# A change to a kernel

A Trainium2 kernel in raw Bass. Each change is traced through the code before it is run; then its result is given, and at the end why.

## The inputs

From the reference program:

~~~python
kernel_name = 'mk_gps_d2_gnn_r32_a1d1ba'
~~~

The reference program's inputs, by name, type and shape:

~~~text
x: float32 [3125, 256]
src: int32 [50000]
dst: int32 [50000]
edge_attr_3: float32 [50000, 3]
L0_gnn_W: float32 [256, 256]
L0_gnn_a_src: float32 [8, 32]
L0_gnn_a_dst: float32 [8, 32]
L0_gnn_edge_W: float32 [256, 3]
L0_gnn_edge_b: float32 [256]
L0_gnn_bias: float32 [256]
L0_mix_wq: float32 [256, 256]
L0_mix_wk: float32 [256, 256]
L0_mix_wv: float32 [256, 256]
L0_mix_wo: float32 [256, 256]
L0_mix_bo: float32 [256]
L0_mix_ln_k_g: float32 [64]
L0_mix_ln_k_b: float32 [64]
L0_mix_ln_v_g: float32 [64]
L0_mix_ln_v_b: float32 [64]
L0_ffn_gate_w: float32 [256, 8]
L0_ffn_gate_b: float32 [8]
L0_ffn_w1: float32 [8, 256, 1024]
L0_ffn_b1: float32 [8, 1024]
L0_ffn_w2: float32 [8, 1024, 256]
L0_ffn_b2: float32 [8, 256]
L1_gnn_W1: float32 [256, 512]
L1_gnn_att_src1: float32 [4, 128]
L1_gnn_att_dst1: float32 [4, 128]
L1_gnn_b1: float32 [512]
L1_gnn_W2: float32 [512, 256]
L1_gnn_att_src2: float32 [1, 256]
L1_gnn_att_dst2: float32 [1, 256]
L1_gnn_b2: float32 [256]
L1_mix_W_qkv: float32 [256, 384]
L1_mix_W_out: float32 [128, 256]
L1_mix_b_out: float32 [256]
L1_ffn_router_w: float32 [32, 256]
L1_ffn_router_b: float32 [32]
L1_ffn_W1: float32 [32, 256, 64]
L1_ffn_b1: float32 [32, 64]
L1_ffn_W2: float32 [32, 64, 256]
L1_ffn_b2: float32 [32, 256]
~~~

## The kernel

This version passes the check below. Parts that the changes do not touch are left out, as marked.

~~~python
from contextlib import ExitStack
import concourse.bass as bass
from concourse import mybir
F32 = mybir.dt.float32
BF16 = mybir.dt.bfloat16
I32 = mybir.dt.int32
FP8 = mybir.dt.float8e4
ALU = mybir.AluOpType
ACT = mybir.ActivationFunctionType
AX = mybir.AxisListType.X
P = 128
N = 3125
D = 256
E = 50000
# ... lines 15 to 18 left out
EB = 256
NB = -(-E // EB)
W = NB + NT - 1
SUB = EB // P
WS = W * SUB
# ... lines 24 to 28 left out
H0, DH0 = 8, 32
MH, MD = 4, 64
# ... lines 31 to 37 left out
WSP = 448
C0, C1, C2 = 16, 32, 112
ROW0 = H0 * (DH0 + 1)
# ... lines 41 to 43 left out
EARLY = {H1: 56, 1: 52}
STAGED_BLOCKS = [b for b in range(NB) if b % 10 in (2, 5, 8)]
RING = 37
AT_SLOT, AT_COUNT = 32, 64
KQ = 5
EARLY0 = 26
HELD_AT = 5120
PEN_AT = {H0: 9900, H1: 10300, 1: 3100}
class Program:
    def __init__(self, nc, stack):
        self.nc, self.stack, self.used = nc, stack, []
    def sbuf(self, name, shape, dt=F32):
        return self.stack.enter_context(self.nc.sbuf_tensor(name, shape, dt))
    def dram(self, name, shape, dt=F32):
        return self.nc.dram_tensor(name, shape, dt, kind="Internal").ap()
class Stage:
    def __init__(self, prog, name):
        self.prog, self.nc, self.name = prog, prog.nc, name
# ... lines 62 to 64 left out
    def sem(self, name):
        s = self.nc.alloc_semaphore(f"{self.name}_{name}")
        self.sems.append(s)
        return s
    def sem_sw(self, name):
        return self.nc.alloc_semaphore(f"{self.name}_{name}")
    def sbuf(self, name, shape, dt=F32):
        return self.stack.enter_context(self.nc.sbuf_tensor(f"{self.name}_{name}", shape, dt))
    def psum(self, name, shape, dt=F32):
# ... lines 74 to 89 left out
        self.prog.used = self.sems
# ... lines 91 to 99 left out
    return engine.bass.Fori(first, last, engines=[engine.engine], head_slot={engine.engine: 0})
class Steps:
    def __init__(self, engine, sem):
        self.engine, self.sem, self.n = engine, sem, 0
# ... lines 104 to 115 left out
    part = slice(c * U, (c + 1) * U)
# ... lines 117 to 128 left out
    part = slice(c * U, (c + 1) * U)
# ... lines 130 to 133 left out
    part = slice(c * U, (c + 1) * U)
# ... lines 135 to 139 left out
def items_project_l0(prog, K, A):
    with Stage(prog, "items") as st:
# ... lines 142 to 154 left out
        count = st.sbuf("count", [P, NT - 1])
# ... lines 156 to 198 left out
        s_xn, s_across, s_xt, s_h, s_hout, s_adout, s_one, s_table = (
# ... lines 200 to 206 left out
        s_count = st.sem("count")
        s_total = st.sem("total")
        s_gather = st.sem_sw("gather")
        s_rows = st.sem("rows")
# ... lines 211 to 221 left out
        block = st.block()
# ... lines 223 to 293 left out
        def _(pool):
# ... lines 295 to 308 left out
            for c in range(WC):
                at = [bass.IndirectOffsetOnAxis(ap=b_col[:, c, a:a + 1], axis=0) for a in range(3)]
# ... lines 311 to 318 left out
            def step(ins):
                n[0] += 1
                ins.then_inc(s_dve, 1)
                dve.wait_ge(s_dve, n[0])
# ... lines 323 to 424 left out
def order_edges(prog, K, A):
    SLOTS = NB * EB
    L = SLOTS // P
    dst = A["dst"].rearrange("b e -> (b e)")
    with Stage(prog, "order") as st:
        here = K.xn[:, 0:2, :].rearrange("p t d -> p (t d)")[:, 0:L].bitcast(I32)
        after = K.xn[:, 2:4, :].rearrange("p t d -> p (t d)")[:, 0:L].bitcast(I32)
# ... lines 432 to 441 left out
        hot = st.sbuf("hot", [P, P])
        count = st.sbuf("count", [P, P])
# ... lines 444 to 447 left out
        pairs = K.arena_a[:, 0:2 * L].bitcast(I32).rearrange("p (j a) -> p j a", a=2)
# ... lines 449 to 455 left out
        s_hot, s_mm, s_used, s_rank, s_step, s_split = (st.sem(n) for n in ("hot", "mm", "used", "rank", "step", "split"))
        block = st.block()
# ... lines 458 to 468 left out
        def _(pool):
# ... lines 470 to 476 left out
            with pool.If(unsorted > 0):
                pool.wait_ge(s_copy, 48)
                for turn, (pi, ai, po, ao) in enumerate(((A["pair"], A["attr_rows"], K.pair_a, K.attr_a),
# ... lines 480 to 484 left out
                    with pool.Fori(0, L) as b:
                        pool.wait_ge(s_used, 2 * L * turn + L + b + 1)
                        pool.nop(nofuse=True)
                        pool.dma_start(pair[:, :], pi[bass.ds(b * P, P), :]).then_inc(s_read, 16)
                        pool.dma_start(attr[:, :], ai[bass.ds(b * P, P), :]).then_inc(s_load, 16)
# ... lines 490 to 492 left out
                        at = bass.IndirectOffsetOnAxis(ap=rank[:, 0:1], axis=0)
                        pool.indirect_dma_start(po, at, pair[:, :], None).then_inc(s_sent, 16)
                        pool.indirect_dma_start(ao, at, attr[:, :], None).then_inc(s_sent, 16)
                        pool.wait_ge(s_sent, 32 * (L * turn + b + 1))
                        pool.nop(nofuse=True).then_inc(s_step, 1)
                pool.dma_start(pairs, K.pair_b.rearrange("(p j) a -> p j a", p=P)).then_inc(s_load, 16)
# ... lines 499 to 508 left out
        def _(pe):
# ... lines 510 to 514 left out
            with pe.If(unsorted > 0):
                with pe.Fori(0, 4 * L) as b:
                    pe.wait_ge(s_hot, b + 1)
# ... lines 518 to 521 left out
        def _(dve):
            dve.wait_ge(s_in, 64)
            dve.tensor_tensor(falls, here, after, ALU.is_gt).then_inc(s_dve, 1)
# ... lines 525 to 530 left out
            with dve.If(unsorted > 0):
                def one_hot(turn, b, n):
# ... lines 533 to 540 left out
                    dve.tensor_scalar(hot[:, :], digit_id[:, :], digit[:, 0:1], None, ALU.is_equal).then_inc(s_hot, 1)
                    dve.wait_ge(s_mm, n + 1)
                dve.sem_inc(s_used, 1)
# ... lines 544 to 570 left out
                for a in range(2):
                    dve.tensor_copy(planes[:, a, :].bitcast(I32), pairs[:, :, a]).then_inc(s_split, 1)
# ... lines 573 to 576 left out
def early_terms(K):
    n = 2 * SUB * H0
    fits = (WSP - WS) // (2 * SUB) + (K.al.shape[1] - WSP * H0) // n
    far = NT * 2 * D
    return K.al[:, WS * H0:WS * H0 + fits * n], K.arena_a[:, far:far + (EARLY0 - fits) * n]
# ... lines 582 to 584 left out
def linear_attention_l0(prog, K, A):
    with Stage(prog, "mix0") as st:
        GS, QR = 2 * SUB, 3
        kv = K.arena_a[:, 0:NT * 2 * D].rearrange("p (t d) -> p t d", t=NT)
        flat = K.xn[:, :, :].rearrange("p t d -> p (t d)")
        square = flat[:, 0:U * 2 * D].rearrange("p (t d) -> p t d", t=U)
        rows = flat[:, U * 2 * D:U * 2 * D + QR * GS * (ROW0 + H0)].rearrange("p (q k r) -> p q k r", q=QR, k=GS)
        terms = [home.rearrange("p (g k h) -> p g k h", k=GS, h=H0) for home in early_terms(K)]
# ... lines 593 to 598 left out
        groups = U * 2 * MH
        gsum = st.sbuf("gsum", [P, groups])
        gmean = st.sbuf("gmean", [P, groups])
        gsq = st.sbuf("gsq", [P, groups])
        gstd = st.sbuf("gstd", [P, groups])
        grstd = st.sbuf("grstd", [P, groups])
# ... lines 605 to 608 left out
        by_head = [part[:, :, :, 0:DH0] for part in near_h]
        feats = K.tab0[:, :, :].rearrange("p t (h r) -> p t h r", h=H0)[:, :, :, 0:DH0]
        home = NT * 3 * (D + H0) // 2
        temps = [flat[:, n * U * D:(n + 1) * U * D] for n in range(2)] + [K.arena_a[:, home + n * U * D:home + (n + 1) * U * D] for n in range(2)]
# ... lines 613 to 616 left out
        part_is = st.sbuf("part_is", [R, 3])
        rest = st.sbuf("rest", [P, NT, H0])
        HB = NB // 2
        block_i = flat[0:HB, 0:2 * EB].rearrange("p (c e) -> p c e", c=2)
        block_f = flat[0:HB, 2 * EB:4 * EB].rearrange("p (c e) -> p c e", c=2)
# ... lines 622 to 628 stand in the diff
        ps_m = st.psum("ps_m", [P, 2, 512])
        s_gath, gathered = K.gath, list(K.gathered)
        s_kept = [st.sem(f"kept{q}") for q in range(QR)]
        s_w, s_kv, s_kvout, s_dve, s_cen, s_sq, s_var, s_std, s_norm = (
            st.sem(n) for n in ("w", "kv", "kvout", "dve", "cen", "sq", "var", "std", "norm"))
# ... lines 634 to 637 left out
        block = st.block()
        @block.sync
        def _(sp):
            sp.dma_start(block_i.bitcast(I32), K.src_s.rearrange("(c p) e -> p c e", c=2)).then_inc(s_block, 16)
# ... lines 642 to 647 left out
            sp.dma_start(wot[:, :, :], A["m0_wot"].rearrange("(k p) n -> p k n", p=P)).then_inc(s_w, 16)
            sp.dma_start(wq[:, :, :], A["m0_wq"].rearrange("(k p) n -> p k n", p=P)).then_inc(s_w, 16)
            sp.dma_start(enc_w[:, :], A["g0_enc"]).then_inc(s_encw, 16)
            load_rows(sp, s_bias, bias[:, 0, :], A["g0_b"])
            load_rows(sp, s_bias, bias[:, 1, :], A["m0_bo"])
# ... lines 653 to 659 stand in the diff
                sp.wait_ge(s_kept[q], 32 * len(range(q, EARLY0, QR)))
        @block.gpsimd
# ... lines 662 to 674 stand in the diff
            for c in range(2):
                for k in range(SUB):
                    ins = pe.transpose(ps_m[:, 0, (c * SUB + k) * HB:(c * SUB + k + 1) * HB], block_f[:, c, k * P:(k + 1) * P], K.ident[0:HB, 0:HB])
            ins.then_inc(s_cols, 1)
            pe.wait_ge(s_wkv, 16 * 2)
# ... lines 680 to 706 left out
        def _(act):
            def tile_out(t):
                act.wait_ge(s_kv, t + 1)
                act.activation(kv[:, t, :], ps_kv[:, t % 4, :], ACT.Copy).then_inc(s_kvout, 1)
# ... lines 711 to 719 left out
            def middle(u):
                act.wait_ge(s_rest, u + 1)
                act.activation(by_head[1][:, u * U:(u + 1) * U], temps[u % 4], ACT.Copy).then_inc(s_round, 1)
            def low(u):
                act.wait_ge(s_lower, u + 1)
                act.activation(by_head[2][:, u * U:(u + 1) * U], temps[u % 4], ACT.Copy).then_inc(s_low, 1)
            act.wait_ge(s_c, 1)
            for u in range(NT // U):
                t = slice(u * U, (u + 1) * U)
                act.activation(by_head[0][:, t], feats[:, t], ACT.Copy).then_inc(s_round, 1)
# ... lines 730 to 732 left out
            middle(4)
            for u in range(1, 5):
                low(u)
        @block.vector
        def _(dve):
# ... lines 738 to 743 stand in the diff
            step(dve.tensor_tensor(index[far], index[far], ahead[far], ALU.subtract))
            dve.tensor_scalar(K.window[AT_COUNT:AT_COUNT + 32, :], index[AT_COUNT:AT_COUNT + 32], 1.0, None, ALU.add)
            step(dve.tensor_scalar(laps[far], index[far], float(RING), None, ALU.is_ge))
# ... lines 747 to 755 stand in the diff
            for c in range(NT // U):
                part = kv[:, c * U:(c + 1) * U, :].rearrange("p t (g d) -> p (t g) d", d=MD)
                view = kv[:, c * U:(c + 1) * U, :].rearrange("p t (a h d) -> p t a h d", a=2, h=MH)
                dve.wait_ge(s_kvout, (c + 1) * U)
                step(dve.tensor_reduce(gsum[:, :], part, AX, ALU.add))
                step(dve.tensor_scalar(gmean[:, :], gsum[:, :], 1.0 / MD, None, ALU.mult))
                dve.tensor_tensor(part, part, gmean[:, :].unsqueeze(2).broadcast_to([P, groups, MD]), ALU.subtract).then_inc(s_cen, 1)
# ... lines 763 to 770 left out
                step(dve.tensor_tensor(part, part, grstd[:, :].unsqueeze(2).broadcast_to([P, groups, MD]), ALU.mult))
# ... lines 772 to 784 left out
            dve.tensor_copy(kvo[:, :, :], ps_m[:, :, 0:D]).then_inc(s_kvos, 1)
# ... lines 786 to 803 left out
            split3(step, [near_h[c][:, :, :, DH0] for c in range(3)], K.att_n[:, :, H0:2 * H0], [rest[:, :, :]] * 2)
# ... lines 805 to 815 left out
        for q in range(QR):
            K.gathered[q] += 16 * GS * len(range(q, EARLY0, QR))
def edge_scores_l0(prog, K, A):
    H, C = H0, C0
    with Stage(prog, "score0") as st:
        G, Q, U2, QR = 2, 5, 2, 6
        GS = G * SUB
        R = ENC_ROWS
# ... lines 824 to 832 stand in the diff
        rows = K.arena_b[:, 0:QR * GS * (ROW0 + H)].rearrange("p (q k r) -> p q k r", q=QR, k=GS)
        ps_en = st.psum("ps_en", [P, U2, 512])
# ... lines 835 to 850 stand in the diff
        block = st.block()
        @block.sync
        def _(sp):
            def load(g):
                q = g % Q
                if g >= Q:
                    sp.wait_ge(s_hot, g - Q + 1)
                    sp.wait_ge(s_en, G * (g - Q + 1))
                planes = K.edge_rows[g:g + 1, :].rearrange("g (m a e) -> g m a e", m=G, a=2)[:, :, 0, :]
                sp.dma_start(rel[:, q, :].rearrange("p (m e) -> p m e", m=G),
                             planes.partition_broadcast(P).rearrange("p g m e -> p (g m) e")).then_inc(s_load[q], 16)
                sp.dma_start(attr[:, q, :], bass.AP(tensor=K.attr_parts.tensor, offset=g * (G * EB), ap=[[0, 3], [W * EB, R // 3], [1, G * EB]])).then_inc(s_load[q], 16)
# ... lines 863 to 870 stand in the diff
            for g in range(groups):
                for n in range(due(g), due(g + 1)):
# ... lines 873 to 880 stand in the diff
            st.clear_stale(pool)
# ... lines 882 to 892 stand in the diff
            pe.wait_ge(s_one, 1)
            with aligned(pe, 0, turns) as i:
                for q in range(Q):
                    g = i * Q + q
                    pe.wait_ge(s_hot, g + 1)
                    for m in range(G):
                        w = g * G + m
                        window = pe.value_load(K.window[0:1, bass.ds(w, 1)], min_val=0, max_val=NT - 1)
                        edges = [slice(m * EB + s * P, m * EB + (s + 1) * P) for s in range(SUB)]
                        pe.wait_ge(s_prod, w + 1)
                        for s in range(SUB):
                            ins = pe.matmul(ps_en[:, m, s * D:(s + 1) * D], lhsT=attr[:, q, edges[s]], rhs=K.enc_rows[:, :], start=True, stop=True)
                        ins.then_inc(s_en, 1)
                        for s in range(SUB):
                            for c in range(3):
                                ins = pe.matmul(ps_hd[:, m, s, 0:D + H], lhsT=hot[:, q, edges[s]],
                                                rhs=near[:, window, c, :], start=(c == 0), stop=(c == 2))
                        ins.then_inc(s_hd, 1)
        @block.scalar
        def _(act):
            def encode(i, q):
                for m in range(G):
                    w = (i * Q + q) * G + m
# ... lines 916 to 931 stand in the diff
                g = i * Q + q
                dve.wait_ge(s_load[q], 32 * (i + 1))
                dve.wait_ge(s_hd, G * g + G)
                dve.tensor_scalar(hot[:, q, :], rel[:, q, :], K.iota_part[:, 0:1], None, ALU.is_equal).then_inc(s_hot, 1)
            def scores(i, q, m):
                w = (i * Q + q) * G + m
# ... lines 938 to 947 stand in the diff
                    if q + 2 < Q:
                        one_hot(i, q + 2)
                    elif not tail:
# ... lines 951 to 956 stand in the diff
            one_hot(0, 0)
            one_hot(0, 1)
# ... lines 959 to 971 stand in the diff
            view = K.al[:, 0:WSP * H].rearrange("p (c j h) -> p j c h", c=C, h=H)
            dve.memset(turned[:, J - spare_rows:, C - 1, :] if J >= spare_rows else turned[:, :, C - spare_rows // J:, :], -BIG)
            for j in range(J):
                n = -(-(WS - j) // J)
                ins = dve.scalar_tensor_tensor(turned[:, j, 0:n, :], view[:, j, 0:n, :], NEG_SLOPE, view[:, j, 0:n, :], ALU.mult, ALU.max)
            ins.then_inc(s_fin, 1)
            dve.wait_ge(s_fin, 2)
        for q in range(QR):
            K.gathered[q] += 16 * GS * len(range(q, late, QR))
def gather_rows(pool, K, column, table, rows, units, s_free):
    Q = rows.shape[1]
    for n, unit in enumerate(units):
# ... lines 984 to 986 left out
        for s in range(SUB):
            pool.indirect_dma_start(rows[:, q, s, :], None, table,
                                    bass.IndirectOffsetOnAxis(ap=column[:, unit * SUB + s:unit * SUB + s + 1], axis=0)).then_inc(K.gath[q], 16)
def store_rows(queue, K, kept, first, rows, count, s_free):
    Q = rows.shape[1]
    for n in range(count):
        q = n % Q
        queue.wait_ge(K.gath[q], K.gathered[q] + 16 * SUB * (n // Q + 1))
        queue.dma_start(kept[(first + n) * EB:(first + n + 1) * EB, :].rearrange("(s p) r -> p s r", p=P),
                        rows[:, q, :, :]).then_inc(s_free[q], 16)
    for q in range(Q):
        queue.wait_ge(s_free[q], 16 * len(range(q, count, Q)))
# ... lines 999 to 1001 left out
def edge_scores_l1(prog, K, name, H, C, RW, table, kept, A):
    with Stage(prog, name) as st:
        G, Q, QL = 2, 5, 10
        GS = G * SUB
        T3 = NT + 3
        TN = NT + 1
        al = K.al[:, 0:WS * H].rearrange("p (s h) -> p s h", h=H)
        flat = K.xn[:, :, :].rearrange("p t d -> p (t d)")
        hot_bits = st.sbuf("hot", [P, QL, G * EB], BF16)
        hot = hot_bits[:, :, :].bitcast(FP8).rearrange("p q (m a e) -> p q m a e", m=G, a=2)
        spare = K.arena_a[:, K.arena_a.shape[1] - WS * T3 // 2:] if H == 1 else K.arena_b[:, 0:WS * T3 // 2]
        pick = spare.bitcast(BF16).rearrange("p (k n) -> p k n", n=T3)
        at = WS * H1
        cols = 3 * TN if H == 1 else H * T3
        prod = flat[:, at:at + Q * GS * cols].rearrange("p (q k n) -> p q k n", q=Q, k=GS)
# ... lines 1017 to 1030 left out
        s_terms, s_turn, s_near, s_mm, s_prod, s_red, s_fin = (
            st.sem(n) for n in ("terms", "turn", "near", "mm", "prod", "red", "fin"))
# ... lines 1033 to 1035 left out
        L = WSP // C * P
# ... lines 1037 to 1042 left out
        block = st.block()
        @block.sync
        def _(sp):
# ... lines 1046 to 1048 left out
            with aligned(sp, 0, turns) as i:
                for q in range(QL):
                    g = i * QL + q
                    sp.wait_ge(s_mm, g + 1)
                    sp.dma_start(hot_bits[:, q, :], K.hots[bass.ds(g * P, P), :]).then_inc(s_load[q], 16)
# ... lines 1054 to 1066 left out
        def _(pe):
            pe.sem_inc(s_mm, QL)
# ... lines 1069 to 1076 left out
            for g in range(W // G):
                    q = g % QL
                    pe.wait_ge(s_load[q], 16 * (g // QL + 1))
                    pe.wait_ge(s_prod, g + 1)
# ... lines 1081 to 1172 left out
def segment_softmax(prog, K, name, H, C, keep_max=None, RW=0, table=None, kept=None, A=None):
    J = WSP // C
    R, L = C * H, J * P
    G = 4 if J % 4 == 0 else 2
    with Stage(prog, name) as st:
        al = K.al[:, 0:WSP * H].rearrange("p (s h) -> p s h", h=H)
# ... lines 1179 to 1197 left out
        early, late = (EARLY[H], len(staged) - EARLY[H]) if table is not None else (0, 0)
# ... lines 1199 to 1209 left out
        block = st.block()
# ... lines 1211 to 1295 left out
        def _(dve):
            n = [0]
            def step(ins):
                n[0] += 1
                ins.then_inc(s_step, 1)
                dve.wait_ge(s_step, n[0])
# ... lines 1302 to 1306 left out
            for d, (out, reset, data, last) in enumerate(((run[:, :], pen_p, score[:, :], L - 1),
# ... lines 1308 to 1315 left out
                flat = [ends_row[:, d, a, :, :].rearrange("p h c -> p (h c)")[:, order] for a in range(2)]
# ... lines 1317 to 1333 left out
def aggregate(prog, K, name, H, RW, table, kept, acc, extra):
    X = extra.shape[2]
    B = 1 if RW <= 512 else 2
    part = -(-(RW + X) // B)
    with Stage(prog, name) as st:
        U2, QH, J = 4, 5, J1
        QS, QD = 3, 7
        size = SUB * B * part
        HALF = 1 if B > 1 else SUB
        al = K.al[:, 0:WS * H].rearrange("p (s h) -> p s h", h=H)
# ... lines 1344 to 1348 left out
        hot = st.sbuf("hot", [P, QH, SUB, P])
        ps = st.psum("ps", [P, U2, B, 512])
        s_gath, gathered = K.gath, list(K.gathered)
        s_rows = [st.sem(f"rows{q}") for q in range(QS)]
        s_ready, s_act, s_sum, s_acc, s_pad, s_one, s_away = (st.sem(n) for n in ("ready", "act", "sum", "acc", "pad", "one", "away"))
        by_act = HALF == SUB
        AHEAD = 3
        if by_act:
            away = st.sbuf("away", [P, 2, SUB, P])
            one = st.sbuf("one", [P, 1])
        direct = [w for w in range(W) if w not in STAGED]
        rows, landed = {}, {}
# ... lines 1361 to 1367 left out
        block = st.block()
# ... lines 1369 to 1387 left out
        def _(act):
# ... lines 1389 to 1400 left out
            for w in range(W):
# ... lines 1402 to 1405 left out
                if HALF < SUB:
                    for h in range(H):
                        cols = rows[w][:, 1, h * (RW // H):(h + 1) * (RW // H)]
# ... lines 1409 to 1426 left out
        def _(dve):
            def message(i, j):
# ... lines 1429 to 1432 left out
                sem, at, per_turn = landed[j]
# ... lines 1434 to 1437 left out
            def add(i, j):
                w = i * J + j
                window = dve.value_load(K.window[0:1, bass.ds(w, 1)], min_val=0, max_val=NT - 1)
# ... lines 1441 to 1461 left out
def aggregate_blocks(prog, K, table, kept, acc, extra):
    RW, X = D + 1, extra.shape[2]
    QM, QH, U2, QS, LEAD, AHEAD, J = 5, 5, 4, 4, 6, 3, J1
    with Stage(prog, "sum_h1") as st:
        al = K.al[:, 0:WS].rearrange("p (s h) -> p s h", h=1)
        home = NT * acc.shape[2]
        home += home % 2
        ring = K.wide[:, home:home + RING * SUB * RW].rearrange("p (q s r) -> p q s r", q=RING, s=SUB)
        at = WSP * 3
        message_rows = K.al[:, at:at + QM * SUB * (RW + X)].rearrange("p (q s r) -> p q s r", q=QM, s=SUB)
        hot = st.sbuf("hot", [P, QH, SUB, P])
        away = st.sbuf("away", [P, 2, SUB, P])
        one = st.sbuf("one", [P, 1])
        ps = st.psum("ps", [P, U2, 512])
        s_gath, gathered = K.gath, list(K.gathered)
        QG = len(s_gath)
        s_rows = [st.sem(f"rows{q}") for q in range(QS)]
        s_block, s_ready, s_act, s_sum, s_acc, s_one, s_away = (st.sem(n) for n in ("block", "ready", "act", "sum", "acc", "one", "away"))
# ... lines 1480 to 1487 left out
        block = st.block()
        @block.sync
        def _(sp):
            n = 0
            for b in range(NB):
                while n < len(STAGED_BLOCKS) and STAGED_BLOCKS[n] <= b + LEAD:
                    at = STAGED_BLOCKS[n]
                    if at >= RING:
                        sp.wait_ge(s_ready, free_after(at))
                    sp.dma_start(ring[:, at % RING, :, :], kept[n * EB:(n + 1) * EB, :].rearrange("(s p) r -> p s r", p=P)).then_inc(s_rows[n % QS], 16)
                    n += 1
                sp.wait_ge(*landed[b])
                sp.sem_inc(s_block, 1)
        @block.gpsimd
        def _(pool):
            st.clear_stale(pool)
            for n, b in enumerate(direct):
                if b >= RING:
                    pool.wait_ge(s_ready, free_after(b))
                if n >= QG:
                    pool.wait_ge(s_gath[n % QG], gathered[n % QG] + 16 * SUB * (n // QG))
                for k in range(SUB):
                    pool.indirect_dma_start(ring[:, b % RING, k, :], None, table,
                                            bass.IndirectOffsetOnAxis(ap=K.src_block[:, b * SUB + k:b * SUB + k + 1], axis=0)).then_inc(s_gath[n % QG], 16)
        @block.scalar
        def _(act):
            def one_hot(w):
# ... lines 1515 to 1520 left out
                act.activation(hot[:, w % QH, :, :], away[:, w % 2, :, :], ACT.Relu, bias=one[:, 0:1], scale=-1.0).then_inc(s_act, 1)
            act.wait_ge(s_one, 1)
            for w in range(AHEAD):
                one_hot(w)
            for w in range(W):
# ... lines 1526 to 1529 left out
                act.activation(message_rows[:, w % QM, :, RW:RW + X], extra[:, w * SUB:(w + 1) * SUB, :], ACT.Copy).then_inc(s_act, 1)
# ... lines 1531 to 1542 left out
        def _(dve):
            def message(i, j):
                w = i * J + j
                slot = dve.value_load(K.window[AT_SLOT:AT_SLOT + 1, bass.ds(w, 1)], min_val=0, max_val=RING - 1)
                count = dve.value_load(K.window[AT_COUNT:AT_COUNT + 1, bass.ds(w, 1)], min_val=1, max_val=NB)
                dve.wait_ge(s_block, count)
                dve.tensor_tensor(message_rows[:, j % QM, :, 0:RW], ring[:, slot, :, :],
                                  al[:, bass.ds(w * SUB, SUB), :].broadcast_to([P, SUB, RW]), ALU.mult).then_inc(s_ready, 1)
            def add(i, j):
                w = i * J + j
                window = dve.value_load(K.window[0:1, bass.ds(w, 1)], min_val=0, max_val=NT - 1)
                dve.wait_ge(s_sum, w + 1)
                dve.wait_ge(s_acc, w + 1)
                dve.tensor_tensor(acc[:, window, :], acc[:, window, :], ps[:, j % U2, 0:RW + X], ALU.add).then_inc(s_acc, 1)
            dve.memset(one[:, :], 1.0).then_inc(s_one, 1)
# ... lines 1558 to 1572 left out
def aggregate_l0(prog, K):
    H, acc = H0, K.acc0
    R = DH0 + 1
    with Stage(prog, "sum0") as st:
        Q, U2, J = 10, 4, 20
        AHEAD = 4
        al = K.al[:, 0:WS * H].rearrange("p (s h) -> p s h", h=H)
        rows = K.xn[:, :, :].rearrange("p t d -> p (t d)")[:, 0:Q * SUB * ROW0].rearrange("p (q s r) -> p q s r", q=Q, s=SUB)
# ... lines 1581 to 1583 left out
        hot = st.sbuf("hot", [P, Q, SUB, P])
        away = st.sbuf("away", [P, 2, SUB, P])
        one = st.sbuf("one", [P, 1])
        ps = st.psum("ps", [P, U2, 512])
        s_zero = st.sem("zero")
        s_rows = [st.sem(f"rows{q}") for q in range(Q)]
        s_one, s_away, s_hot, s_hot2, s_msg0, s_msg1, s_sum, s_acc = (st.sem(n) for n in ("one", "away", "hot", "hot2", "msg0", "msg1", "sum", "acc"))
        turns = W // J
        block = st.block()
        @block.sync
        def _(sp):
# ... lines 1595 to 1602 stand in the diff
            def distance(i, n):
                w, d = i * J + by_act[n], i * NA + n
                act.wait_ge(s_hot, d + 1)
                for s in range(SUB):
                    ins = act.activation(away[:, n % 2, s, :], K.iota_row[:, :], ACT.Abs, bias=K.rel_col[:, bass.ds(w * SUB + s, 1)], scale=-1.0)
                ins.then_inc(s_away, 1)
            def one_hot(i, n):
# ... lines 1610 to 1613 left out
                act.activation(hot[:, j % Q, :, :], away[:, n % 2, :, :], ACT.Relu, bias=one[:, 0:1], scale=-1.0).then_inc(s_hot, 1)
            act.sem_inc(s_hot, 2)
            act.wait_ge(s_one, 1)
# ... lines 1617 to 1626 left out
        def _(pool):
            st.clear_stale(pool)
            with aligned(pool, 0, turns) as i:
                for j in range(J):
                    w, q = i * J + j, j % Q
                    pool.wait_ge(s_rows[q], 16 * (i * (J // Q) + j // Q + 1))
# ... lines 1633 to 1637 left out
        def _(pe):
            pe.sem_inc(s_sum, Q)
            with aligned(pe, 0, turns) as i:
                for j in range(J):
                    w, q, u = i * J + j, j % Q, j % U2
                    if j in made:
                        pe.wait_ge(s_hot, i * len(by_act) + made[j] + 3)
                    else:
                        pe.wait_ge(s_hot2, i * len(by_dve) + by_dve.index(j) + 1)
# ... lines 1647 to 1653 left out
        def _(dve):
            def message(i, j):
                w, q = i * J + j, j % Q
                dve.wait_ge(s_rows[q], 16 * (i * (J // Q) + j // Q + 1))
# ... lines 1658 to 1665 left out
            def add(i, j):
                w, u = i * J + j, j % U2
                window = dve.value_load(K.window[0:1, bass.ds(w, 1)], min_val=0, max_val=NT - 1)
                dve.wait_ge(s_sum, w + 1 + Q)
                dve.wait_ge(s_acc, w + U2)
                dve.tensor_tensor(acc[:, window, :], acc[:, window, :], ps[:, u, 0:ROW0], ALU.add).then_inc(s_acc, 1)
            dve.sem_inc(s_acc, U2)
            dve.memset(one[:, :], 1.0).then_inc(s_one, 1)
# ... lines 1674 to 1690 left out
def first_best(dve, step, logits, bias, code, EX, tmp, best, hot, pick):
    shape = [P, NT, EX]
# ... lines 1693 to 1706 left out
def finish_route_l0(prog, K, A):
    FAR = 1.0e6
    with Stage(prog, "route0") as st:
# ... lines 1710 to 1719 left out
        logits, tmp, hot, before, placed = (st.sbuf(n, [P, NT, E0]) for n in ("logits", "tmp", "hot", "before", "placed"))
# ... lines 1721 to 1725 left out
        s_joined, s_var, s_std, s_rstd, s_xn, s_turn, s_xt = (st.sem(n) for n in ("joined", "var", "std", "rstd", "xn", "turn", "xt"))
        ps_c = st.psum("ps_c", [P, 2, 512])
        s_w, s_const, s_logits, s_dve, s_hot, s_count = (st.sem(n) for n in ("w", "const", "logits", "dve", "hot", "count"))
# ... lines 1729 to 1731 left out
        block = st.block()
# ... lines 1733 to 1755 left out
        def _(pe):
# ... lines 1757 to 1774 left out
            flat = hot[:, :, :].rearrange("p t e -> p (t e)")
# ... lines 1776 to 1789 left out
            def step(ins):
                n[0] += 1
                ins.then_inc(s_dve, 1)
                dve.wait_ge(s_dve, n[0])
# ... lines 1794 to 1832 left out
def experts_l0(prog, K, A):
    FC = F0 // P
    M = -(-CAP // P)
    size = [min(P, CAP - m * P) for m in range(M)]
    with Stage(prog, "moe0") as st:
        a = K.arena_a
        w1, w2 = expert_weights_l0(K)
        at = 4 * F0 + 2 * FC * D
        rows = [a[:, at + e * M * D:at + (e + 1) * M * D].rearrange("p (m d) -> p m d", m=M) for e in range(2)]
# ... lines 1842 to 1849 left out
        T3, QR, LAG = NT + 3, 8, 3
# ... lines 1851 to 1854 left out
        hot = hot_bits.bitcast(FP8)
        groups = W // 2
# ... lines 1857 to 1859 left out
        s_pick, s_picks, s_hot = st.sem("pick"), st.sem_sw("picks"), st.sem("hot")
# ... lines 1861 to 1864 left out
        block = st.block()
# ... lines 1866 to 1962 left out
def join_project_l1(prog, K, A):
# ... lines 1964 to 1966 left out
    with Stage(prog, "join0") as st:
# ... lines 1968 to 1984 left out
        s_w, s_wa, s_dve, s_one, s_mul, s_scaled, s_var, s_std, s_rstd = (
            st.sem(n) for n in ("w", "wa", "dve", "one", "mul", "scaled", "var", "std", "rstd"))
        s_xn, s_turn, s_xt, s_h, s_a, s_row, s_att = (st.sem(n) for n in ("xn", "turn", "xt", "h", "a", "row", "att"))
        block = st.block()
# ... lines 1989 to 2111 left out
def linear_attention_l1(prog, K, A):
    KD = LH * LD
    with Stage(prog, "mix1") as st:
# ... lines 2115 to 2117 left out
        RW = H1 * (DH1 + 1)
# ... lines 2119 to 2123 left out
        G = -(-N // 512)
# ... lines 2125 to 2137 left out
        block = st.block()
# ... lines 2139 to 2222 left out
def self_weights(dve, act_exp, step, K, acc_den, kept, has, H, t):
    own, m, top, f1, f2, u, den = (t[n] for n in ("own", "m", "top", "f1", "f2", "u", "den"))
    shape = [P, NT, H]
# ... lines 2226 to 2242 left out
def middle_l1(prog, K, A):
    R = DH1 + 1
    HW = H1 * DH1
    with Stage(prog, "mid1") as st:
# ... lines 2247 to 2262 left out
        s_one, s_weights = st.sem("one"), st.sem("weights")
        h2 = K.tab2
        block = st.block()
# ... lines 2266 to 2338 left out
            def step(ins):
                n[0] += 1
                ins.then_inc(s_dve, 1)
                dve.wait_ge(s_dve, n[0])
# ... lines 2343 to 2362 left out
def finish_route_l1(prog, K, A):
    with Stage(prog, "route1") as st:
# ... lines 2365 to 2369 left out
        shape = [P, NT, E1]
# ... lines 2371 to 2377 left out
        logits, tmp, hot, total = (K.al[:, k * WIDE:(k + 1) * WIDE].rearrange("p (t e) -> p t e", e=E1) for k in range(4))
        upto, before, placed = (K.arena_b[:, k * WIDE:(k + 1) * WIDE].rearrange("p (t e) -> p t e", e=E1) for k in range(3))
# ... lines 2380 to 2383 left out
        which = st.sbuf("which", [P, T1])
# ... lines 2385 to 2389 left out
        s_w, s_const, s_logits, s_dve, s_hot, s_count, s_slot = (st.sem(n) for n in ("w", "const", "logits", "dve", "hot", "count", "slot"))
        s_sent = st.sem_sw("sent")
        halves = ((0, 512), (512, WIDE))
        block = st.block()
# ... lines 2394 to 2411 left out
        def _(pe):
# ... lines 2413 to 2429 left out
            flat = hot.rearrange("p t e -> p (t e)")
# ... lines 2431 to 2492 left out
def experts_l1(prog, K, A):
    with Stage(prog, "moe1") as st:
        Q, U2 = 4, 2
        sizes = {"rows": D, "w": 2 * F1 + D, "xs_t": 2 * P, "h_t": P, "y": D}
        at, tile = 0, {}
# ... lines 2498 to 2500 left out
        rows, w, xs_t, h_t, y = tile.values()
# ... lines 2502 to 2506 left out
        s_b, s_one, s_t, s_xt, s_h, s_ht, s_y, s_yb = (st.sem(n) for n in ("b", "one", "t", "xt", "h", "ht", "y", "yb"))
        turns = T1 // Q
        block = st.block()
# ... lines 2510 to 2560 left out
        def _(act):
# ... lines 2562 to 2569 left out
            def turn(i, tail=False):
                for q in range(Q):
# ... lines 2572 to 2579 left out
                    act.activation(h_t[0:F1, q, :], ps_h[0:F1, q % U2, 0:P], ACT.Relu, bias=b1[:, bass.ds(expert, 1)]).then_inc(s_ht, 1)
# ... lines 2581 to 2584 left out
        def _(dve):
# ... lines 2586 to 2606 left out
            dve.sem_inc(s_xt, U2)
            dve.sem_inc(s_yb, U2)
            dve.memset(h_t[F1:F1 + 1, :, :], 1.0).then_inc(s_one, 1)
# ... lines 2610 to 2617 left out
        def _(pool):
            st.clear_stale(pool)
            with pool.Fori(0, turns) as i:
                for q in range(Q):
# ... lines 2622 to 2624 left out
                    pool.dma_start(K.y_slots1[bass.ds(j * P, P), :], y[:, q, :]).then_inc(s_out[q], 16)
            for q in range(Q):
                pool.wait_ge(s_out[q], 16 * turns)
def combine_l1(prog, K, out):
    with Stage(prog, "join1") as st:
# ... lines 2630 to 2632 left out
        block = st.block()
        @block.gpsimd
        def _(pool):
            st.clear_stale(pool)
            for t in range(NT):
                pool.indirect_dma_start(y[:, t, :], None, K.y_slots1, bass.IndirectOffsetOnAxis(ap=K.slot_to[:, t:t + 1], axis=0)).then_inc(s_y[t // U], 16)
# ... lines 2639 to 2663 left out
    for H, C, RW, table, kept, acc in ((H1, C1, H1 * (DH1 + 1), K.table1, K.kept1, K.acc1),
                                       (1, C2, D + 1, K.table2, K.kept2, K.acc2)):
# ... lines 2666 to 2679 left out
def build(nc, A, out):
    with ExitStack() as stack:
        prog = Program(nc, stack)
        K = Keep()
        K.x = prog.sbuf("x", [P, NT, D])
        K.wide = prog.sbuf("wide", [P, NT * 526 + NT * D + 2 * NPAD])
        K.arena_a = K.wide[:, 0:NT * 526]
        K.xn = K.wide[:, NT * 526:NT * (526 + D)].rearrange("p (t d) -> p t d", t=NT)
        K.xn_t = K.wide[:, NT * (526 + D):].rearrange("p (k n) -> p k n", k=2)
        K.ident = prog.sbuf("ident", [P, P])
        K.iota_row = prog.sbuf("iota_row", [P, P])
        K.iota_part = prog.sbuf("iota_part", [P, 1])
        K.eps = prog.sbuf("eps", [P, 1])
        K.enc_rows = prog.sbuf("enc_rows", [ENC_ROWS, D], BF16)
        K.src_col = prog.sbuf("src_col", [P, WS], I32)
        K.rel_col = prog.sbuf("rel_col", [P, WS])
        K.last_col = prog.sbuf("last_col", [P, WS])
        K.hi_col = prog.sbuf("hi_col", [P, WS], BF16)
        K.window = prog.sbuf("window", [P, W], I32)
        K.src_block = prog.sbuf("src_block", [P, NB * SUB], I32)
        K.src_s = prog.dram("src_s", [NB, EB], I32)
        K.dst_s = prog.dram("dst_s", [NB, EB], I32)
        K.attr_s = prog.dram("attr_s", [3 * NB, EB])
        K.pair_a, K.pair_b = (prog.dram(f"pair_{n}", [NB * EB, 2], I32) for n in "ab")
        K.attr_a, K.attr_b = (prog.dram(f"attr_{n}", [NB * EB, 3]) for n in "ab")
        K.slots1 = prog.dram("slots1", [T1 * P, D])
        K.y_slots1 = prog.dram("y_slots1", [T1 * P, D])
        K.expert_at = prog.sbuf("expert_at", [P, T1], I32)
        K.slots = prog.dram("slots", [E0 * CAP, D])
        K.key_flat = prog.dram("key_flat", [WS * P + 2])
        K.attr_parts = prog.dram("attr_parts", [ENC_ROWS // 3, W * EB], BF16)
# ... lines 2711 to 2717 stand in the diff
        K.al = prog.sbuf("al", [P, WSP * (2 * H1 + 1)])
        K.slot_to = prog.sbuf("slot_to", [P, NT], I32)
        K.slot_from = prog.sbuf("slot_from", [P, NT], I32)
        K.gate = prog.sbuf("gate", [P, NT])
        K.y_slots = prog.dram("y_slots", [E0 * CAP, D])
        K.table1 = prog.dram("table1", [NPAD, H1 * (DH1 + 1)])
        K.table2 = prog.dram("table2", [NPAD, D + 1])
        K.hots = prog.dram("hots", [W // 2 * P, 2 * EB], BF16)
        K.picks = prog.dram("picks", [P, WS * (NT + 3)], BF16)
        K.kept1 = prog.dram("kept1", [len(STAGED) * EB, H1 * (DH1 + 1)])
        K.kept2 = prog.dram("kept2", [len(STAGED_BLOCKS) * EB, D + 1])
        width = H1 * (DH1 + 1) + H1 + 1
        K.acc1 = K.arena_a[:, 0:NT * (width + width % 2)].rearrange("p (t c) -> p t c", t=NT)
        K.acc2 = K.arena_a[:, 0:NT * (D + 3)].rearrange("p (t c) -> p t c", t=NT)
        K.tab2 = K.arena_b[:, 0:NT * (D + 1)].rearrange("p (t c) -> p t c", t=NT)
        K.att_n = prog.sbuf("att_n", [P, NT, 2 * H0])
        K.mix = prog.sbuf("mix", [P, 2, D])
        K.gath = [nc.alloc_semaphore(f"gath{q}") for q in range(8)]
        K.gathered = [0] * 8
# ... lines 2737 to 2784 left out
~~~

## The check

Each version is built for the chip and then run in the instruction-level simulator with its race detector on. The run must end, and the outputs must be finite and agree with the reference within bounds. A version can fail by a data race, a semaphore race, a deadlock, NaN or inf, wrong values, a read of memory that it has not written, or a refusal by the build. The simulator fills memory that was never written with NaN and refuses most reads of bytes that still belong to an earlier tile. The race detector takes semaphore waits and drains, with what follows from them, as order. Queue order serves between TensorE's matmuls and transposes, except in the row-tile case below; on another engine it does not order a compute instruction's write after an earlier compute instruction's read, whatever the distance. It also counts as data races, when nothing orders them, two engines on one PSUM bank and 32-partition quadrant, reads included; two matmuls from different row tiles of one tiling mode into one bank and quadrant; and two Pool instructions in which different Q7 cores both read or both write the same 16 partitions, the cores being counted from each operand's start partition. A wait on an engine's compute instruction covers its earlier compute instructions. Most reads of SBUF or PSUM bytes last written under another tensor's name are refused, padding included.

## Change 1, to the kernel above

~~~diff
--- before.py
+++ after.py
@@ -622,7 +622,7 @@
         ahead = flat[:, 4 * EB:4 * EB + W]
         index = flat[:, 5 * EB:5 * EB + W]
         laps = flat[:, 6 * EB:6 * EB + W]
-        s_block, s_index, s_cast, s_cols = (st.sem(n) for n in ("block", "index", "cast", "cols"))
+        s_block, s_index, s_cast, s_cols, s_listed = (st.sem(n) for n in ("block", "index", "cast", "cols", "listed"))
         s_encw, s_round, s_rest, s_lower, s_low = (st.sem(n) for n in ("encw", "round", "rest", "lower", "low"))
         ps_kv = st.psum("ps_kv", [P, 4, 512])
         ps_c = st.psum("ps_c", [P, 2, 512])
@@ -653,7 +653,7 @@
             for g in range(EARLY0):
                 q = g % QR
                 sp.wait_ge(s_gath[q], gathered[q] + 16 * GS * (g // QR + 1))
-                sp.dma_start(K.edge_h0[g * GS * P:(g + 1) * GS * P, :].rearrange("(k p) r -> p k r", p=P),
+                sp.dma_start(K.edge_h0[EB + g * GS * P:EB + (g + 1) * GS * P, :].rearrange("(k p) r -> p k r", p=P),
                              rows[:, q, :, 0:ROW0]).then_inc(s_kept[q], 16)
                 sp.dma_start(terms[0][:, g, :, :] if g < half else terms[1][:, g - half, :, :], rows[:, q, :, ROW0:ROW0 + H0]).then_inc(s_kept[q], 16)
             for q in range(QR):
@@ -662,13 +662,14 @@
         def _(pool):
             st.clear_stale(pool)
             pool.iota(index, [[1, W]], base=0, channel_multiplier=0, allow_small_or_imprecise_dtypes=True).then_inc(s_index, 1)
+            pool.wait_ge(s_listed, 1)
             for g in range(EARLY0):
                 q = g % QR
                 if g >= QR:
                     pool.wait_ge(s_kept[q], 32 * (g // QR))
                 for k in range(GS):
                     pool.indirect_dma_start(rows[:, q, k, :], None, K.table0[:, :],
-                                            bass.IndirectOffsetOnAxis(ap=K.src_col[:, g * GS + k:g * GS + k + 1], axis=0)).then_inc(s_gath[q], 16)
+                                            bass.IndirectOffsetOnAxis(ap=K.src_block[:, g * GS + k:g * GS + k + 1], axis=0)).then_inc(s_gath[q], 16)
         @block.tensor
         def _(pe):
             pe.wait_ge(s_cast, 1)
@@ -738,6 +739,9 @@
             step = Steps(dve, s_dve)
             dve.wait_ge(s_block, 16)
             dve.tensor_copy(block_f, block_i.bitcast(I32)).then_inc(s_cast, 1)
+            dve.wait_ge(s_cols, 1)
+            dve.tensor_copy(K.src_block[:, :].rearrange("e (c p k) -> e c p k", c=2, k=SUB),
+                            ps_m[:, 0, 0:NB * SUB].rearrange("e (c k p) -> e c p k", c=2, k=SUB)).then_inc(s_listed, 1)
             dve.wait_ge(s_index, 1)
             far = slice(0, P)
             step(dve.tensor_copy(ahead[far], K.window[far, :]))
@@ -747,9 +751,6 @@
             for lap in range(2, (NB - 1) // RING + 1):
                 step(dve.scalar_tensor_tensor(laps[far], index[far], float(lap * RING), laps[far], ALU.is_ge, ALU.add))
             step(dve.scalar_tensor_tensor(K.window[AT_SLOT:AT_SLOT + 32, :], laps[AT_SLOT:AT_SLOT + 32], -float(RING), index[AT_SLOT:AT_SLOT + 32], ALU.mult, ALU.add))
-            dve.wait_ge(s_cols, 1)
-            step(dve.tensor_copy(K.src_block[:, :].rearrange("e (c p k) -> e c p k", c=2, k=SUB),
-                                 ps_m[:, 0, 0:NB * SUB].rearrange("e (c k p) -> e c p k", c=2, k=SUB)))
             dve.wait_ge(s_w, 16 * 6)
             dve.wait_ge(s_bias, 32)
             step(dve.tensor_tensor(bias[:, 0, :], bias[:, 0, :], bias[:, 1, :], ALU.add))
@@ -824,9 +825,12 @@
         al = K.al[:, 0:WS * H].rearrange("p (s h) -> p s h", h=H)
         near = near_parts(K)[0]
         flat = K.xn[:, :, :].rearrange("p t d -> p (t d)")
-        al2 = flat[:, 0:WS * H].rearrange("p (s h) -> p s h", h=H)
-        enc = flat[:, WS * H:WS * H + U2 * SUB * ROW0].rearrange("p (u n) -> p u n", u=U2)
-        prod = flat[:, WS * H + U2 * SUB * ROW0:WS * H + 2 * U2 * SUB * ROW0].rearrange("p (u n) -> p u n", u=U2)
+        at = (1 + NB) * SUB * H
+        of_block = flat[:, 0:at].rearrange("p (b n) -> p b n", b=1 + NB)
+        enc = flat[:, at:at + U2 * SUB * ROW0].rearrange("p (u n) -> p u n", u=U2)
+        at += U2 * SUB * ROW0
+        wide = SUB * H * (DH0 + 2)
+        prod = flat[:, at:at + U2 * wide].rearrange("p (u k r) -> p u k r", u=U2, r=DH0 + 2)
         rel = st.sbuf("rel", [P, Q, G * EB], BF16)
         hot = st.sbuf("hot", [P, Q, G * EB], BF16)
         attr = st.sbuf("attr", [R, Q, G * EB], BF16)
@@ -835,16 +839,23 @@
         ps_hd = st.psum("ps_hd", [P, U2, SUB, 512])
         s_load = [st.sem(f"load{q}") for q in range(Q)]
         s_gath, gathered = K.gath, list(K.gathered)
-        s_hot, s_fin, s_copied, s_one, s_en, s_hd, s_enc, s_prod, s_red = (
-            st.sem(n) for n in ("hot", "fin", "copied", "one", "en", "hd", "enc", "prod", "red"))
+        s_hot, s_fin, s_one, s_en, s_hd, s_enc, s_prod, s_red = (
+            st.sem(n) for n in ("hot", "fin", "one", "en", "hd", "enc", "prod", "red"))
         s_kept = [st.sem(f"kept{q}") for q in range(QR)]
         turns = W // (G * Q)
         groups = turns * Q
-        LATE = 2
-        late = groups - EARLY0
-        terms = [home.rearrange("p (s h) -> p s h", h=H) for home in early_terms(K)]
+        pairs = NB // 2
+        late = pairs - EARLY0
+        homes = early_terms(K)
+        s_home, s_known, s_src, s_late = (st.sem(n) for n in ("home", "known", "src", "late"))
+        BEHIND = 2
         def due(g):
-            return max(0, g) * late // groups
+            return min(late, max(0, g) * late // (groups - 9))
+        def known_by(g):
+            return G * (EARLY0 + due(g - 1) - BEHIND)
+        at += U2 * wide
+        joined = next(w for w in range(0, W, G) if w + G > known_by(w // G))
+        deferred = flat[:, at:at + (W - joined) * SUB * H].rearrange("p (w n) -> p w n", n=SUB * H)
         L = WSP // C * P
         pen = K.arena_a[0:C * H, PEN_AT[H]:PEN_AT[H] + L // 2 + 1].bitcast(BF16)[:, 0:L + 1]
         s_pen = st.sem("pen")
@@ -863,8 +874,16 @@
             def keep(n):
                 g, q = EARLY0 + n, n % QR
                 sp.wait_ge(s_gath[q], gathered[q] + 16 * GS * (n // QR + 1))
-                sp.dma_start(K.edge_h0[g * GS * P:(g + 1) * GS * P, :].rearrange("(k p) r -> p k r", p=P),
+                sp.dma_start(of_block[:, 1 + g * G:1 + (g + 1) * G, :].rearrange("p b n -> p (b n)").rearrange("p (k h) -> p k h", h=H),
+                             rows[:, q, :, ROW0:ROW0 + H]).then_inc(s_kept[q], 16)
+                sp.dma_start(K.edge_h0[EB + g * GS * P:EB + (g + 1) * GS * P, :].rearrange("(k p) r -> p k r", p=P),
                              rows[:, q, :, 0:ROW0]).then_inc(s_kept[q], 16)
+                if n >= BEHIND:
+                    known(n - BEHIND)
+            def known(n):
+                sp.wait_ge(s_kept[n % QR], 32 * (n // QR + 1))
+                sp.sem_inc(s_known, G)
+            sp.sem_inc(s_known, EARLY0 * G)
             for g in range(Q):
                 load(g)
             sp.dma_start(pen, bass.AP(tensor=K.pen.tensor, offset=0, ap=[[L, C], [0, H], [1, L + 1]])).then_inc(s_pen, 16)
@@ -873,8 +892,8 @@
                     keep(n)
                 if g + Q < groups:
                     load(g + Q)
-            for q in range(QR):
-                sp.wait_ge(s_kept[q], 16 * len(range(q, late, QR)))
+            for n in range(late - BEHIND, late):
+                known(n)
             sp.wait_ge(s_pen, 16)
         @block.gpsimd
         def _(pool):
@@ -882,11 +901,10 @@
             for n in range(late):
                 g, q = EARLY0 + n, n % QR
                 if n >= QR:
-                    pool.wait_ge(s_copied, n - QR + 1)
-                    pool.wait_ge(s_kept[q], 16 * (n // QR))
+                    pool.wait_ge(s_kept[q], 32 * (n // QR))
                 for k in range(GS):
                     pool.indirect_dma_start(rows[:, q, k, :], None, K.table0[:, :],
-                                            bass.IndirectOffsetOnAxis(ap=K.src_col[:, g * GS + k:g * GS + k + 1], axis=0)).then_inc(s_gath[q], 16)
+                                            bass.IndirectOffsetOnAxis(ap=K.src_block[:, g * GS + k:g * GS + k + 1], axis=0)).then_inc(s_gath[q], 16)
         @block.tensor
         def _(pe):
             pe.sem_inc(s_hd, G * Q)
@@ -916,16 +934,32 @@
                     act.wait_ge(s_en, w + 1)
                     act.activation(enc[:, m, :].rearrange("p (k r) -> p k r", r=DH0 + 1)[:, :, 0:DH0],
                                    ps_en[:, m, :].rearrange("p (k d) -> p k d", d=DH0), ACT.Relu).then_inc(s_enc, 1)
-            def sources(n):
-                g, q = EARLY0 + n, n % QR
-                act.wait_ge(s_gath[q], gathered[q] + 16 * GS * (n // QR + 1))
-                act.activation(al2[:, g * GS:(g + 1) * GS, :], rows[:, q, :, ROW0:ROW0 + H], ACT.Copy).then_inc(s_copied, 1)
+                    if w < joined + U2:
+                        act.wait_ge(s_red, w + 1)
+                    if w < joined:
+                        act.activation(prod[:, m, :, DH0 + 1], terms_of(w), ACT.Copy).then_inc(s_src, 1)
+                    elif w < joined + U2:
+                        act.activation(prod[:, m, :, DH0 + 1], of_block[:, 0, :], ACT.Copy).then_inc(s_src, 1)
+                    else:
+                        act.sem_inc(s_src, 1)
+            def terms_of(w):
+                count = act.value_load(K.window[AT_COUNT:AT_COUNT + 1, w:w + 1], min_val=1, max_val=NB)
+                act.wait_ge(s_known, count)
+                return of_block[:, count, :]
+            here = SUB * H
+            for home in homes:
+                end = here + home.shape[1]
+                act.activation(flat[:, here:end], home, ACT.Copy).then_inc(s_home, 1)
+                here = end
+            act.wait_ge(s_home, 1 + len(homes))
+            w = joined
             for g in range(groups):
                 encode(g // Q, g % Q)
-                for n in range(due(g - LATE), due(g - LATE + 1)):
-                    sources(n)
-            for n in range(due(groups - LATE), late):
-                sources(n)
+                while w < W and joined <= w < known_by(g) and w < G * g:
+                    act.activation(deferred[:, w - joined, :], terms_of(w), ACT.Copy).then_inc(s_late, 1)
+                    w += 1
+            for w in range(w, W):
+                act.activation(deferred[:, w - joined, :], terms_of(w), ACT.Copy).then_inc(s_late, 1)
         @block.vector
         def _(dve):
             def one_hot(i, q):
@@ -938,10 +972,11 @@
                 dve.wait_ge(s_hd, w + 1 + G * Q)
                 dve.wait_ge(s_enc, w + 1)
                 dve.wait_ge(s_red, w + 1)
-                dve.tensor_tensor(prod[:, m, :].rearrange("p (s d) -> p s d", s=SUB), enc[:, m, :].rearrange("p (s d) -> p s d", s=SUB),
-                                  ps_hd[:, m, :, 0:ROW0], ALU.mult).then_inc(s_prod, 1)
+                dve.tensor_tensor(prod[:, m, :, 0:DH0 + 1].rearrange("p (s h) r -> p s h r", s=SUB), enc[:, m, :].rearrange("p (s h r) -> p s h r", s=SUB, h=H),
+                                  ps_hd[:, m, :, 0:ROW0].rearrange("p s (h r) -> p s h r", h=H), ALU.mult).then_inc(s_prod, 1)
                 dve.wait_ge(s_prod, w + 1 + U2)
-                dve.tensor_reduce(al[:, bass.ds(w * SUB, SUB), :], prod[:, m, :].rearrange("p (s h r) -> p s h r", s=SUB, h=H),
+                dve.wait_ge(s_src, w + 1)
+                dve.tensor_reduce(al[:, bass.ds(w * SUB, SUB), :].rearrange("p s h -> p (s h)"), prod[:, m, :, :],
                                   AX, ALU.add).then_inc(s_red, 1)
             def turn(i, tail=False):
                 for q in range(Q):
@@ -951,6 +986,7 @@
                         one_hot(i + 1, q + 2 - Q)
                     for m in range(G):
                         scores(i, q, m)
+            dve.memset(of_block[:, 0, :], 0.0).then_inc(s_home, 1)
             dve.sem_inc(s_prod, U2)
             dve.sem_inc(s_red, U2)
             dve.memset(enc.rearrange("p u (k r) -> p (u k) r", r=DH0 + 1)[:, :, DH0:DH0 + 1], 1.0).then_inc(s_one, 1)
@@ -959,13 +995,10 @@
             with aligned(dve, 0, turns - 1) as i:
                 turn(i)
             turn(turns - 1, tail=True)
-            dve.wait_ge(s_copied, late)
             dve.wait_ge(s_red, W + U2)
-            here = 0
-            for part in terms:
-                dve.tensor_tensor(al[:, here:here + part.shape[1], :], al[:, here:here + part.shape[1], :], part, ALU.add)
-                here += part.shape[1]
-            dve.tensor_tensor(al[:, here:, :], al[:, here:, :], al2[:, here:, :], ALU.add).then_inc(s_fin, 1)
+            dve.wait_ge(s_late, W - joined)
+            tail = al[:, joined * SUB:, :].rearrange("p (w s) h -> p w (s h)", s=SUB)
+            dve.tensor_tensor(tail, tail, deferred, ALU.add).then_inc(s_fin, 1)
             dve.wait_ge(s_fin, 1)
             J, spare_rows = WSP // C, WSP - WS
             turned = flat[:, 0:WSP * H].rearrange("p (j c h) -> p j c h", c=C, h=H)
@@ -1595,8 +1628,9 @@
             with aligned(sp, 0, turns) as i:
                 for j in range(J):
                     w, q = i * J + j, j % Q
+                    count = sp.value_load(K.window[AT_COUNT:AT_COUNT + 1, bass.ds(w, 1)], min_val=1, max_val=NB)
                     sp.wait_ge(s_sum, w + 1)
-                    sp.dma_start(rows[:, q, :, :], K.edge_h0[bass.ds(w * EB, EB), :].rearrange("(s p) r -> p s r", p=P)).then_inc(s_rows[q], 16)
+                    sp.dma_start(rows[:, q, :, :], K.edge_h0[bass.ds(count * EB, EB), :].rearrange("(s p) r -> p s r", p=P)).then_inc(s_rows[q], 16)
         @block.scalar
         def _(act):
             NA = len(by_act)
@@ -2711,7 +2745,7 @@
         K.edge_rows = prog.dram("edge_rows", [W // 2, 2 * 2 * EB], BF16)
         K.pen = prog.dram("pen", [WSP * P + 1], BF16)
         K.table0 = prog.dram("table0", [NPAD, ROW0 + H0])
-        K.edge_h0 = prog.dram("edge_h0", [W * EB, ROW0])
+        K.edge_h0 = prog.dram("edge_h0", [(1 + NB) * EB, ROW0])
         K.arena_b = prog.sbuf("arena_b", [P, NT * H0 * (DH0 + 1)])
         K.tab0 = K.arena_b[:, :].rearrange("p (t r) -> p t r", t=NT)
         K.acc0 = K.arena_a[:, 0:NT * H0 * (DH0 + 1)].rearrange("p (t r) -> p t r", t=NT)
~~~

### Trace

1. Hunks in order.
- mix0 gains `s_listed`. Early stores shift by EB rows. Pool waits on `s_listed` and gathers through `K.src_block`. The `ps_m` to `src_block` copy moves earlier.
- score0 gains `of_block`, a 34-wide `prod`, `deferred`, and `s_home`, `s_known`, `s_src`, `s_late`. `al2` and `s_copied` go. `keep` issues two DMAs.
- ACT writes the source term into `prod` column 33. The reduce adds it, and a tail add covers late windows.
- sum0 reads `edge_h0` by block count. `edge_h0` becomes (1+NB)*EB rows.

2. Constants: NT=25, NB=196, W=220, SUB=2, WS=440, ROW0=264. `early_terms` has n=32. With H1=4, which fits `K.al`'s use, al is 4032 wide and fits=2+14=16. The homes are then 512 and 320 columns.

3. Does the moved copy in mix0 deadlock or lose order? DVE: wait `s_block`, cast (`s_cast`), `dve.wait_ge(s_cols, 1)`, copy. PE begins with `pe.wait_ge(s_cast, 1)`, transposes and increments `s_cols`, so there is no cycle. The copy reads 392 fp32 columns of `ps_m` bank 0, written by those transposes. Column (c*2+k)*98+p holds block c*98+p, half k, and the destination is (c p k), which matches. Pool reads `src_block` only after `s_listed`. PE's later reuse of `ps_m` is in omitted lines; the copy is now earlier on DVE, so later DVE signals still cover it. With U=5, the gather rows start at flat column 2560, above `laps` (1536 to 1756).

4. Do the rows in `edge_h0` agree? Group g stores 512 rows at 256+512g, so block b sits at (1+b)*256. The last, g=97, ends at 256+98*512=50432=197*256. Count is w-window+1, that is block+1, so `bass.ds(count * EB, EB)` names the right block with 1 ≤ count ≤ 196. Rows 0 to 255 are never read.

5. Space in flat (6400 columns). `of_block` is 197*16=3152. enc adds 1056, giving 4208. wide=544, so prod adds 1088, giving 5296. late=72 and due(g)=min(72, 72g//101). `joined` needs 2g+2 > 48+2*due(g-1). At g=77, due(76)=54 and 156>156 is false. At g=78, due(77)=54 and 158>156 is true. So joined=156, deferred is 64*16=1024, and the end is 6320. It fits.

6. Is all of `of_block` written before reading? DVE zeroes entry 0. ACT copies homes to columns 16..528 and 528..848; 848=53*16, the end of the 52 early blocks. `act.wait_ge(s_home, 1 + len(homes))` needs all three increments. DMAs fill entries 1+2g and 2+2g for g=26..97, ending at entry 196. The home in al (3520..4032) misses the al writes (0..3520). The arena home (12800..13120) misses pen (9900 to about 11693).

7. `s_known`: starts at 52, then +2 per `known(n)` after `s_kept[n % 6] >= 32*(n//6+1)`. Both DMAs of keep(n) make 32, and keep(n+6) needs a gather which Pool issues only after `s_kept[q]` reaches 32*(n//6+1). No partial count is mixed in. The final value is 52+144=196. Pool's wait for n=6 is 32, covering the store and the term copy of slot 0, so dropping `s_copied` is covered.

8. Can ACT wait for a block SP cannot deliver? In group g, count ≤ 2g+2 for g<78, within known_by(g)=2*(24+due(g-1)). SP reaches that after the keeps of its iteration g-2. The waits before those, in load(g+2) at iteration g-3, need `s_hot >= g-2` and `s_en >= 2(g-2)`, which are earlier groups. First trip: g=0 needs count ≤2, known 52. At g=77: count ≤156, known_by 156. Deferred terms check `w < known_by(g)`. At the end SP calls known(70) and known(71), so 196 arrives. No cycle.

9. prod slots: src(w) waits `s_red >= w+1`; with the initial 2, reduce w-2 is done. tt(w) waits the same. The columns 0:33 and 33 are disjoint. The reduce waits for tt through `s_prod >= w+3` and for ACT through `s_src >= w+1`. ACT src(w) depends on reduce(w-2), whose src(w-2) is earlier, so there is no cycle. Windows 156 and 157 write zero in both slots, which later windows keep.

10. `act.sem_inc(s_src, 1)` first runs at w=158, without waiting for src(157). Its `s_en >= 159` wait implies tt(156), not src(157)'s completion. The PSUM page of the Trainium skill says a sequencer increment does not wait for engine completion, so on silicon DVE's `s_src >= 158` for w=157 could be met early. Under the stated check, a wait on an engine's compute instruction covers its earlier compute instructions, and both increments come from ACT in program order. Whether a bare semaphore increment counts as such an instruction is not settled by the text. This stays open as a possible C or B. Only this one transition is exposed; later increments are all bare ones.

11. Shapes: tt has [P,2,8,33] on all three, three free dims, which the 3-D pattern allows. Only one input is PSUM. The reduce goes [P,16,34] to [P,16]. The ACT copies are [P,16], and the DMA is [P,4,8]. ACT makes 220 value loads in unrolled code; whether registers are recycled is builder behaviour not shown. SP makes 20 per loop body, as DVE does in sum0.

12. Values: previously al added the source term for every window, and now it is inside the reduce for w<156 and in the tail for 156..219. The tail add starts at al row 312=156*2, matching deferred. Each window takes the term of its block, so the values agree if `src_col` repeats the block's sources, whose making is left out. `s_late` totals 64=W-joined.

13. Overwrite by `turned` (flat 0..3584): DVE has waited for `s_late`, covering ACT's `of_block` reads. The DMA writes into it are covered since the last window's count is 196 and ACT waited on `s_known` for it. enc is finished by `s_red >= 222`.

14. Weighing: sizes, indices and waits close by number. The riskiest new access is the reduce's read of `prod` column 33, closed by `dve.wait_ge(s_src, w + 1)` except for the mixed increment at w=158, which is the main danger (C). ACT registers are a smaller one. The forecast is a pass, with moderate confidence.

Verdict before the run: it passes the check (chance of passing: 62 in 100).

### Result

The version failed with a semaphore race.

~~~text
SemaphoreRace: Activation (I-7706) increments semaphore 209:score0_src from 158 to 159 and is not ordered after DVE (I-36027)'s wait for it >= 157, which can be met by Activation (I-7699) (incremented it to 157) and also by this update: on hardware the wait may pass after either.
~~~

## Trying a fix

Step 10 found it: Activation's 158-to-159 update is the bare `act.sem_inc(s_src, 1)` at w=158, and DVE's wait for >= 157 is w=156's. It must follow the completed copies; a wait on `s_red` alone would leave w=157's wait for >= 158 exposed.

~~~diff
--- before.py
+++ after.py
@@ -942,4 +942,5 @@
                         act.activation(prod[:, m, :, DH0 + 1], of_block[:, 0, :], ACT.Copy).then_inc(s_src, 1)
                     else:
+                        act.wait_ge(s_src, w)
                         act.sem_inc(s_src, 1)
             def terms_of(w):
~~~

At w=158 the new wait needs `s_src` at 158, so the copies of windows 156 and 157 have completed before the bare increment; it is then ordered after every increment that DVE's earlier waits counted. Later windows wait for counts already issued by the same engine, so no cycle arises, and no space or total changes. The main remaining risk is a second fault later in the stage, such as in the deferred terms or `sum0`. Chance of passing: 77 in 100.

The patched version passed the check.

The check passes, so waiting for the engine's own count is enough order here; the patched version was not run on a chip. It cures the fault and keeps the bare increments. By the code `act.wait_ge(s_src, w)` decides at w=158; from w=159 it follows bare increments already in order. "Step 10 found it" is too broad: step 10 named w=157's wait. That `s_red` alone falls short holds by the code for `act.wait_ge(s_red, w + 1)`, which at w=158 proves reduce(156) only. It is not true for every count: `s_red >= 160` at w=158 would prove reduce(157), and with it that DVE has passed its waits for 157 and 158. Neither wait was run before the bare increment.

## Why change 1 failed

The rule that decides is this: an increment that a `>=` wait did not count is safe when it is ordered after that wait, or after the increments that the wait counted. Either order would do.

At w=158 the failing code gave neither. ACT's gate there is `act.wait_ge(s_en, w + 1)`. It proves tt(156), which DVE runs before its `s_src` wait for window 156. Nor does it prove that the column 33 copies of windows 156 and 157 have completed.

Before the change no bare increment stood among the copies. Each `s_copied` increment rode on an `act.activation`, and DVE waited once for the whole count before its add.

On a chip, the PSUM page of the Trainium skill says that a sequencer semaphore operation may fire while earlier engine work is in flight, so a bare increment could stand in for an unfinished column 33 write. The window is narrow, since a product and a matmul come first. Harm is possible but not run.

The trace in hindsight. Step 10 stood on the right line and derived "implies tt(156), not src(157)'s completion", but looked only at window 157's wait. It did not ask about window 156's, which is open too: reading `scores` in order (product, `s_prod` wait, `s_src` wait, reduce) shows that `s_en` proves the product alone.

Its claim "Only this one transition is exposed" is false. In the failing version at w=159, `s_en >= 160` proves tt(157), neither DVE's wait for 158 nor the completion of src(157).

Step 9's claim that the reduce waits "for ACT through `s_src >= w+1`" fails in that version at windows 156 and 157, because a bare increment can stand in the count for a copy that has not completed.

Step 10 also left open whether a bare increment counts as covered by the order of its engine. The run settles that it is not ordered after the unfinished copies. In the patched version ACT waits for them.

Step 14 repeated that only the increment at w=158 was open, named C the main danger and still forecast a pass.

To carry over. When a branch replaces an engine-attached increment with a bare `sem_inc`, check that the waits or drains before it prove one of two things for each earlier `>=` wait on that semaphore: that the consumer has passed it, or that the increments it counts have completed. Proof that the consumer's preceding instruction finished is not enough.
